# A change to a kernel

A Trainium2 kernel in raw Bass. Each change is traced through the code before it is run; then its result is given, and at the end why.

## The inputs

The reference program's inputs, by name, type and shape:

~~~text
x: float32 [32, 64, 256]
ctx_2048: float32 [32, 64, 256]
mask_BxS2_bf1: bool [32, 64]
L0_xattn_ln1_w: float32 [256]
L0_xattn_ln1_b: float32 [256]
L0_xattn_q_w: float32 [256, 256]
L0_xattn_q_b: float32 [256]
L0_xattn_k_w: float32 [256, 256]
L0_xattn_k_b: float32 [256]
L0_xattn_v_w: float32 [256, 256]
L0_xattn_v_b: float32 [256]
L0_xattn_cproj_w: float32 [256, 256]
L0_xattn_cproj_b: float32 [256]
L0_xattn_ln2_w: float32 [256]
L0_xattn_ln2_b: float32 [256]
L0_xattn_fc_w: float32 [256, 1024]
L0_xattn_fc_b: float32 [1024]
L0_xattn_proj_w: float32 [1024, 256]
L0_xattn_proj_b: float32 [256]
~~~

## The kernel

This version passes the check below. Parts that the changes do not touch are left out, as marked.

~~~python
from contextlib import ExitStack
import numpy as np
import concourse.bass as bass
from concourse import mybir
F32 = mybir.dt.float32
F32R = mybir.dt.float32r
BF16 = mybir.dt.bfloat16
U8 = mybir.dt.uint8
ALU = mybir.AluOpType
ACT = mybir.ActivationFunctionType
AX = mybir.AxisListType
P = 128
B, S, D, H = 32, 64, 256, 16
HD = D // H
INNER = 4 * D
N = B * S
KC = D // P
MB = INNER // P
GT = 256
TT = GT // P
G = N // GT
# ... lines 22 to 25 left out
MASKED = -(2.0 ** 100)
PARTS = 3
Q_SLOTS = (0, 0, 0, 1, 1, 2)
K_SLOTS = (0, 1, 2, 0, 1, 0)
MASK_ROW = HD * len(Q_SLOTS)
# ... lines 31 to 37 stand in the diff
def head_pos(h):
    return (h % 8) * 2 + h // 8
class Group:
    def __init__(self, j, c):
        self.j, self.c = j, c
        self.slot = c % 2
    def count(self, per_group, k=0):
        const = per_group * self.c + k
        if isinstance(self.j, int):
            return 2 * per_group * self.j + const
        return self.j * (2 * per_group) + const
    def loads(self, per_load, before=0):
        const = per_load * (self.c // 2 + 1 - before)
        if isinstance(self.j, int):
            return per_load * self.j + const
        return self.j * per_load + const
    def start(self):
        return self.count(GT)
def wait(eng, sem, value):
    if isinstance(value, int) and value <= 0:
        return
    eng.wait_ge(sem, value)
def build(nc, x, ctx_t, mask, cols, cproj_b, proj_b, q_w, k_w, v_w, cproj_w, fc_w, proj_w, out):
# ... lines 61 to 63 left out
    out_rows = out.rearrange("(t p) d -> p t d", p=P)
    with ExitStack() as stack:
# ... lines 66 to 72 left out
        w_raw = {n: sb(f"w_raw_{n}", [P, KC, D]) for n in names}
        w_hi = {n: sb(f"w_hi_{n}", [P, KC, D], F32R) for n in names}
        w_lo = {n: sb(f"w_lo_{n}", [P, KC, D], F32R) for n in names}
        fc_raw = sb("fc_raw", [P, KC, INNER])
        fc_hi = sb("fc_hi", [P, KC, INNER], F32R)
        fc_lo = sb("fc_lo", [P, KC, INNER], F32R)
        proj_raw = sb("proj_raw", [P, MB, D])
        proj_hi = sb("proj_hi", [P, MB, D], F32R)
        proj_lo = sb("proj_lo", [P, MB, D], F32R)
        col = sb("col", [P, N_COLS])
        q_bias = sb("q_bias", [P, KC])
        fc_bias = sb("fc_bias", [P, MB])
# ... lines 85 to 124 left out
        hb = [sb(f"hb{s}", [P, TT, D]) for s in range(2)]
# ... lines 126 to 140 left out
        bank5 = psum("bank5", [P, 2, 256])
# ... lines 142 to 144 left out
        w_loaded = {n: sem(f"w_loaded_{n}") for n in ("q", "k", "v", "c", "fc", "proj")}
# ... lines 146 to 150 left out
        q_stacked = [sem(f"q_stacked{s}") for s in range(2)]
        k_stacked = [sem(f"k_stacked{s}") for s in range(2)]
        stored = [sem(f"stored{s}") for s in range(2)]
# ... lines 154 to 158 left out
        stacks_set = [sem(f"stacks_set{s}") for s in range(2)]
# ... lines 160 to 162 left out
        w_high = sem("w_high")
        w_split = sem("w_split")
        bias_summed = sem("bias_summed")
        bias_ready = sem("bias_ready")
# ... lines 167 to 172 left out
        shifted = sem("shifted")
# ... lines 174 to 177 left out
        mlp_made = sem("mlp_made")
        k_lead = sem("k_lead")
        k_second = sem("k_second")
        q_lead = sem("q_lead")
        q_second = sem("q_second")
# ... lines 183 to 203 left out
        k_left = sem("k_left")
        q_left = sem("q_left")
# ... lines 206 to 212 left out
        y_made = sem("y_made")
        ctx_high = sem("ctx_high")
        ctx_split = sem("ctx_split")
        rs1_made = sem("rs1_made")
        rs2_made = sem("rs2_made")
        xb_made = sem("xb_made")
        hb_made = sem("hb_made")
        k_third = sem("k_third")
        q_third = sem("q_third")
        o_split = sem("o_split")
        block = stack.enter_context(nc.Block())
        def set_stack(eng, s, stacks, word):
            eng.memset(stacks[s][MASK_ROW:P, :, :].rearrange("p h t -> p (h t)").bitcast(F32), word) \
               .then_inc(stacks_set[s], 1)
        def first_full(c):
            return c.c == 0 and isinstance(c.j, int)
        def late(g):
            return isinstance(g.j, int) and g.count(1) >= G - 2
        def fc_bank(g, m):
            return (bank5, bank6)[m % 2] if late(g) else (bank4, bank5)[m % 2]
        def mlp_out(g, t):
# ... lines 234 to 253 stand in the diff
                for k in range(PARTS):
                    sp.wait_ge(made[k], g.count(1, 1))
                    for n in range(len(slots)):
                        if slots[n] == k:
                            sp.dma_start(stacks[g.slot][HD * n:HD * (n + 1), :, :]
                                         .rearrange("r (h m) t -> r h (m t)", m=KC),
                                         part[name, k][:].rearrange("p m t -> p (m t)")) \
                              .then_inc(stacked[g.slot], 16)
            def stack_mask(g):
                sp.dma_start(k_stack[g.slot][MASK_ROW:MASK_ROW + 1, :, :],
                             mask_row[0:1, bass.ds(g.start(), GT)].unsqueeze(1).broadcast_to([1, H, GT])) \
                  .then_inc(k_stacked[g.slot], 16)
            def stack_k(g):
                stack_up(g, "k", K_SLOTS, k_stack, k_stacked, (k_lead, k_second, k_third))
            def stack_q(g):
                stack_up(g, "q", Q_SLOTS, q_stack, q_stacked, (q_lead, q_second, q_third))
            def first_step(a):
                stack_k(a)
                sp.wait_ge(stacks_set[0], 1)
# ... lines 273 to 296 stand in the diff
                sp.dma_start(x_in[g.slot][:], x_rows[:, bass.ds(g.count(TT), TT), :]).then_inc(x_loaded[g.slot], 16)
            def load_ctx(g):
                wait(sp, ctx_split, g.count(1, -1))
                sp.dma_start(ctx_in[g.slot][:],
                             ctx_v[:, :, bass.ds(g.start(), GT)]).then_inc(ctx_loaded[g.slot], 16)
            def load_w(name, dst, w):
                sp.dma_start(dst[:], w.rearrange("(k p) n -> p k n", p=P)).then_inc(w_loaded[name], 16)
            load_ctx(Group(0, 0))
            load_w("k", w_raw["k"], k_w)
            load_x(Group(0, 0))
            load_w("v", w_raw["v"], v_w)
            sp.dma_start(col[:], cols[:, :]).then_inc(col_loaded, 16)
            load_w("q", w_raw["q"], q_w)
            sp.dma_start(mask_u8[:], mask.rearrange("(a n) -> a n", a=1)).then_inc(mask_loaded, 16)
            load_w("c", w_raw["c"], cproj_w)
            sp.dma_start(cb_rows[:], cproj_b.rearrange("(a n) -> a n", a=1).broadcast_to([P, D])).then_inc(rows_loaded, 16)
            load_w("fc", fc_raw, fc_w)
            sp.dma_start(pb_rows[:], proj_b.rearrange("(a n) -> a n", a=1).broadcast_to([P, D])).then_inc(rows_loaded, 16)
            load_ctx(Group(0, 1))
# ... lines 316 to 332 stand in the diff
        def _(pool):
            gp = nc.gpsimd
            gp.memset(ident[:], 0.0).then_inc(idents_zeroed, 1)
            gp.memset(ident_b[:], 0.0).then_inc(idents_zeroed, 1)
            gp.memset(power[:], -0.5)
# ... lines 338 to 348 left out
            def rest_of_ctx(a):
                pool.wait_ge(ctx_loaded[a.slot], a.loads(16))
                wait(pool, v_made, a.count(1))
                pool.wait_ge(ctx_high, a.count(1, 1))
                gp.tensor_tensor(ctx_lo[:], ctx_in[a.slot][:], ctx_hi[:].bitcast(F32),
                                 ALU.subtract).then_inc(ctx_split, 1)
            def scale_1(a):
                pool.wait_ge(var1_made, a.count(1, 1))
                wait(pool, z_made, a.count(1))
                gp.tensor_tensor(rs1[:], ve1[:], power[:], ALU.pow).then_inc(rs1_made, 1)
            def x_and_bias(a):
                pool.wait_ge(x_loaded[a.slot], a.loads(16))
                wait(pool, hid_made, a.count(2, -2))
# ... lines 362 to 410 stand in the diff
                if not (isinstance(g.j, int) and g.c == 0):
                    wait(pool, stacked[before.slot], before.loads(per_load))
                gp.tensor_tensor(part[n, 2][:], rest[n][:], part[n, 1][:], ALU.subtract).then_inc(made, 1)
            def row_scale(g, p):
                pool.wait_ge(var2_made, g.count(2, p + 1))
                gp.tensor_tensor(rs2[:, p:p + 1], ve2[:, p:p + 1], power[:, 0:1], ALU.pow).then_inc(rs2_made, 1)
            def keep_hidden(g, p):
                pool.wait_ge(hid_made, g.count(2, p + 1))
                if p == 0:
                    wait(pool, y_made, g.count(1, -1))
                gp.tensor_tensor(hb[g.slot][:, p, :], hid[:, p, :], pb_rows[:], ALU.add).then_inc(hb_made, 1)
            def rest_of_o(g, p):
# ... lines 423 to 429 stand in the diff
            def fetch_table(func):
                sc.activation(table_scratch[:], power[0:1, 0:1], func)
            def lead(g, n, made, bank, bias, stacked, per_load, first):
                act.wait_ge(made, g.count(1, 1))
                before = Group(g.j, g.c - 1)
                if not (isinstance(g.j, int) and g.c == 0):
                    wait(act, stacked[before.slot], before.loads(per_load))
                for m in range(KC):
                    last = sc.activation(part[n, 0][:, m, :], bank[:, m, :], ACT.Identity, bias=bias[:, m:m + 1])
                last.then_inc(first, 1)
            def second(g, n, left, made):
                act.wait_ge(left, g.count(1, 1))
                sc.copy(part[n, 1][:], rest[n][:]).then_inc(made, 1)
            def keep_maxima(g, p):
                act.wait_ge(n_turned, g.count(2, p + 1))
                wait(act, shifted, g.count(4, 2 * p))
                sc.copy(n_t[:], n_t_ps).then_inc(n_kept, 1)
            def exp(g, p):
                wait(act, weighed, g.count(2, p - 1))
                for s in range(2):
                    act.wait_ge(shifted, g.count(4, 2 * p + s + 1))
                    sc.activation(probs[p][:, 4 * s:4 * s + 4, :, :],
                                  scores[:, s, :].rearrange("p (h b q) -> p h b q", h=4, b=2),
                                  ACT.Exp, scale=SCALE).then_inc(exped, 1)
            def o_lead(g, p):
                act.wait_ge(o_made, g.count(2, p + 1))
                wait(act, projected, g.count(2, p))
                sc.copy(o_hi[:], o[:]).then_inc(o_high, 1)
            def chunk(g, m):
                act.wait_ge(fc_made, g.count(4, m + 1))
                for h in range(2):
                    last = sc.activation(gelu[:, 2 * m + h, :], fc_bank(g, m)[:, h, :], ACT.Gelu_apprx_tanh,
                                         bias=fc_bias[:, 2 * m + h:2 * m + h + 1])
                last.then_inc(gelued, 1)
            def high(dst, src, count):
                sc.copy(dst[:], src[:]).then_inc(count, 1)
            def high_of_ctx(a):
                act.wait_ge(ctx_loaded[a.slot], a.loads(16))
                wait(act, v_made, a.count(1))
                high(ctx_hi, ctx_in[a.slot], ctx_high)
            def high_of_z2(c):
                act.wait_ge(z2_turned, c.count(1, 1))
                wait(act, fc_made, c.count(4))
                high(z2_hi, bank0, z2_high)
            def keep_even_v(a, zeroed=False):
# ... lines 475 to 477 left out
                wait(act, weighed, a.count(2, -2))
                for par in range(2):
                    last = sc.copy(
                        v_bd[a.slot][S * par:S * par + S, :, :, par, :]
# ... lines 482 to 484 left out
            def high_of_z(a):
                act.wait_ge(z_turned, a.count(1, 1))
                wait(act, q_made, a.count(1))
                high(z_hi, bank1, z_high)
            def lead_k(a):
# ... lines 490 to 495 stand in the diff
                high_of_ctx(a)
                act.wait_ge(w_loaded["q"], 16)
                act.wait_ge(col_loaded, 16)
                for k in range(KC):
                    w1 = col[:, COLS["ln1_w"] + k:COLS["ln1_w"] + k + 1]
                    last = sc.activation(w_hi["q"][:, k, :], w_raw["q"][:, k, :], ACT.Copy, scale=w1)
                last.then_inc(w_high, 1)
                act.wait_ge(w_loaded["v"], 16)
# ... lines 504 to 575 stand in the diff
            def rest_of_w(name, count):
                dve.wait_ge(w_high, count)
                ve.tensor_tensor(w_lo[name][:], w_raw[name][:], w_hi[name][:].bitcast(F32),
                                 ALU.subtract).then_inc(w_split, 1)
            def carry_wait():
                ve.memset(wait_carrier[:], 0.0)
            def maxima(g, p):
                dve.wait_ge(scored, g.count(2, p + 1))
                ve.reduce_max(mx[:], scores[:, :, :].rearrange("p s (h k) -> p (s h) k", k=S),
                              AX.X).then_inc(maxed, 1)
                dve.wait_ge(maxed, g.count(2, p + 1))
                wait(dve, n_turned, g.count(2, p))
                ve.tensor_scalar(n_parts[:, 0, :], mx[:], -1.0, None, ALU.mult).then_inc(n_lead, 1)
                dve.wait_ge(n_lead, g.count(2, p + 1))
                ve.scalar_tensor_tensor(n_rest[:], mx[:], -1.0, n_parts[:, 0, :],
                                        ALU.mult, ALU.subtract).then_inc(n_left, 1)
                dve.wait_ge(n_left, g.count(2, p + 1))
                ve.tensor_copy(n_parts[:, 1, :], n_rest[:]).then_inc(n_second, 1)
                dve.wait_ge(n_second, g.count(2, p + 1))
                ve.tensor_tensor(n_parts[:, 2, :], n_rest[:], n_parts[:, 1, :], ALU.subtract).then_inc(n_split, 1)
            def hidden(g, p):
# ... lines 597 to 599 left out
                wait(dve, hb_made, g.count(2, p - 1))
                ve.tensor_tensor(hid[:, p, :], bank[:, 0, :], xb[g.slot][:, p, :], ALU.add).then_inc(hid_made, 1)
                dve.wait_ge(hid_made, g.count(2, p + 1))
                ve.bn_stats(st2[:, p, :], hid[:, p, :]).then_inc(st2_made, 1)
            def variance2(g, p):
                dve.wait_ge(st2_made, g.count(2, p + 1))
                carry_wait()
                ve.bn_aggr(mv2[:, p, :], st2[:, p, :]).then_inc(mv2_made, 1)
                dve.wait_ge(mv2_made, g.count(2, p + 1))
                ve.tensor_scalar(ve2[:, p:p + 1], mv2[:, p, 1:2], EPS, None, ALU.add).then_inc(var2_made, 1)
            def normal2(g, p):
                dve.wait_ge(rs2_made, g.count(2, p + 1))
                wait(dve, z2_turned, g.count(1))
                ve.tensor_scalar(z2[:, p, :], hid[:, p, :], mv2[:, p, 0:1], rs2[:, p:p + 1],
                                 ALU.subtract, ALU.mult).then_inc(z2_made, 1)
# ... lines 615 to 621 left out
            def outputs(g, p):
# ... lines 623 to 627 left out
            def output(c):
                dve.wait_ge(mlp_made, c.count(1, 1))
                dve.wait_ge(hb_made, c.count(2, 2))
                wait(dve, stored[c.slot], c.loads(16, before=1))
                ve.tensor_tensor(y[c.slot][:], (bank4 if late(c) else bank6)[:], hb[c.slot][:], ALU.add).then_inc(y_made, 1)
            def parts_of(g, m):
# ... lines 634 to 639 left out
            def stats1(a):
                dve.wait_ge(x_loaded[a.slot], a.loads(16))
                for t in range(TT):
                    last = ve.bn_stats(st1[:, t, :], x_in[a.slot][:, t, :])
                last.then_inc(st1_made, 1)
            def variance1(a):
# ... lines 646 to 652 left out
            def normal1(a):
# ... lines 654 to 659 left out
            def left_k(a):
                left(a, "k", k_lead, bank0, col[:, COLS["k_b"]:COLS["k_b"] + KC], k_third, k_left)
            def left_q(a):
                left(a, "q", q_lead, bank1, q_bias, q_third, q_left)
            def keep_odd_v(a):
# ... lines 665 to 672 left out
            def rest_of_z(a):
                dve.wait_ge(z_high, a.count(1, 1))
                wait(dve, q_made, a.count(1))
                ve.tensor_tensor(z_lo[:], bank1[:], z_hi[:].bitcast(F32), ALU.subtract).then_inc(z_split, 1)
            def rest_of_ctx(a):
                dve.wait_ge(ctx_high, a.count(1, 1))
                wait(dve, v_made, a.count(1))
                ve.tensor_tensor(ctx_lo[:], ctx_in[a.slot][:], ctx_hi[:].bitcast(F32),
                                 ALU.subtract).then_inc(ctx_split, 1)
            def rest_of_z2(c):
                dve.wait_ge(z2_high, c.count(1, 1))
                wait(dve, fc_made, c.count(4))
                ve.tensor_tensor(z2_lo[:], bank0[:], z2_hi[:].bitcast(F32), ALU.subtract).then_inc(z2_split, 1)
            def first_step(a):
# ... lines 687 to 693 left out
                ve.memset(ones_bd[:], 0.0).then_inc(ones_zeroed, 1)
                dve.wait_ge(ones_zeroed, 1)
                for w in range(2):
                    ve.memset(ones_bd[S * w:S * w + S, w, :], 1.0).then_inc(ones_ready, 1)
                normal1(a)
                dve.wait_ge(w_high, 2)
                for k in range(KC):
                    w1 = col[:, COLS["ln1_w"] + k:COLS["ln1_w"] + k + 1]
                    last = ve.scalar_tensor_tensor(w_lo["q"][:, k, :], w_raw["q"][:, k, :], w1,
                                                   w_hi["q"][:, k, :].bitcast(F32), ALU.mult, ALU.subtract)
                last.then_inc(w_split, 1)
                left_k(a)
                rest_of_z(a)
                rest_of_w("v", 3)
                dve.wait_ge(bias_summed, 1)
                ve.tensor_tensor(q_bias[:], bank7[:, 0, 0, 0:KC], col[:, COLS["q_b"]:COLS["q_b"] + KC],
                                 ALU.add).then_inc(bias_ready, 1)
# ... lines 711 to 804 stand in the diff
            def three_pass(out_ap, a_hi, a_lo, b_hi, b_lo, first, last):
                mm(out_ap, a_hi, b_hi, start=first, stop=False, skip_group_check=True)
                mm(out_ap, a_lo, b_hi, start=False, stop=False, skip_group_check=True)
                return mm(out_ap, a_hi, b_lo, start=False, stop=last, skip_group_check=True)
            def by_feature(bank, name, r_hi, r_lo):
                for m in range(KC):
                    cols_m = slice(P * m, P * m + P)
                    for k in range(KC):
                        last = three_pass(bank[:, m, :], w_hi[name][:, k, cols_m], w_lo[name][:, k, cols_m],
# ... lines 814 to 820 left out
            def score(g, p):
                wait(pe, exped, g.count(4, 2 * p))
# ... lines 823 to 888 left out
            def make_v(a, t):
# ... lines 890 to 900 left out
            def turn_z(a):
                pe.wait_ge(z_made, a.count(1, 1))
                wait(pe, hid_made, a.count(2, -3))
                turn(bank1, z).then_inc(z_turned, 1)
# ... lines 905 to 907 left out
            def make_q(a):
                pe.wait_ge(z_split, a.count(1, 1))
                by_feature(bank1, "q", z_hi, z_lo).then_inc(q_made, 1)
# ... lines 911 to 917 left out
            def first_step(a):
# ... lines 919 to 930 left out
                pe.wait_ge(w_loaded["c"], 16)
# ... lines 932 to 935 left out
                last.then_inc(bias_summed, 1)
            def first_score(g):
                pe.wait_ge(k_stacked[g.slot], g.loads(16 * LOADS_K))
                pe.wait_ge(q_stacked[g.slot], g.loads(16 * LOADS_Q))
# ... lines 940 to 947 left out
            def mlp_chunks(c, chunks):
                for m in chunks:
                    pe.wait_ge(g_split, c.count(4, m + 1))
                    for t in range(TT):
                        last = mlp(c, m, t)
                return last
            def share_of_fc_bias(blocks):
# ... lines 955 to 984 stand in the diff
                project(b, 1, a)
                pe.wait_ge(w_split, 7)
            def full_step(a, b, c):
                turn_maxima(b, 0)
                if not first_full(c):
                    make_k(a)
                shift(b, 0)
                make_v(a, 0)
# ... lines 993 to 997 left out
                pe.wait_ge(k_left, a.count(1, 1))
# ... lines 999 to 1016 left out
                mlp_chunks(c, (2, 3)).then_inc(mlp_made, 1)
            def last_attention(b, c):
# ... lines 1019 to 1026 left out
                shift(b, 1)
                pe.wait_ge(y_made, c.count(1))
                fc_chunk(c, 1)
                weigh(b, 1)
                for m in (2, 3):
# ... lines 1032 to 1040 stand in the diff
                pe.wait_ge(z2_split, c.count(1, 1))
                for m in range(FC_CHUNKS):
                    if m >= 2:
                        pe.wait_ge(gelued, c.count(4, m - 1))
                    fc_chunk(c, m)
                pe.wait_ge(y_made, c.count(1))
                for t in range(TT):
                    for m in range(FC_CHUNKS):
# ... lines 1049 to 1064 stand in the diff
    from concourse.bass_utils import run_bass_kernel_spmd
    def by_partition(name):
        return np.asarray(inputs["L0_xattn_" + name]).reshape(-1, P).T
    def head_minor(w):
        halves = w.reshape(*w.shape[:-1], KC, P // HD, HD)
# ... lines 1070 to 1089 left out
~~~

## The check

Each version is built for the chip and then run in the instruction-level simulator with its race detector on. The run must end, and the outputs must be finite and agree with the reference within bounds. A version can fail by a data race, a semaphore race, a deadlock, NaN or inf, wrong values, a read of memory that it has not written, or a refusal by the build. The simulator fills memory that was never written with NaN and refuses most reads of bytes that still belong to an earlier tile. The race detector takes semaphore waits and drains, with what follows from them, as order. Queue order serves between TensorE's matmuls and transposes, except in the row-tile case below; on another engine it does not order a compute instruction's write after an earlier compute instruction's read, whatever the distance. It also counts as data races, when nothing orders them, two engines on one PSUM bank and 32-partition quadrant, reads included; two matmuls from different row tiles of one tiling mode into one bank and quadrant; and two Pool instructions in which different Q7 cores both read or both write the same 16 partitions, the cores being counted from each operand's start partition. A wait on an engine's compute instruction covers its earlier compute instructions. Most reads of SBUF or PSUM bytes last written under another tensor's name are refused, padding included.

## Change 1, to the kernel above

~~~diff
--- before.py
+++ after.py
@@ -31,7 +31,6 @@
 LOADS_Q = len(Q_SLOTS)
 LOADS_K = len(K_SLOTS) + 1
 FC_CHUNKS = MB // 2
-LOOPED = False
 PAIR_OF_ONES = float(np.array([0x3F803F80], np.uint32).view(np.float32)[0])
 COLS = {"ln1_w": 0, "ln1_b": 2, "q_b": 4, "k_b": 6, "v_b": 8, "ln2_w": 10, "ln2_b": 12, "fc_b": 14}
 N_COLS = 14 + MB
@@ -234,20 +233,17 @@
             if late(g) and g.count(1) == G - 1 and t:
                 return bank7[:, 0, :, :].rearrange("p k t -> p (k t)")
             return (bank4 if late(g) else bank6)[:, t, :]
-        def run_steps(eng, first_step, step, first=3, last=G - 2):
+        def run_steps(eng, first_step, second_step, full_step, last_attention, last_mlp):
             first_step(Group(0, 0))
-            step(Group(0, 1), Group(0, 0), None)
-            for i in range(1, first):
-                step(Group(0, i + 1), Group(0, i), Group(0, i - 1))
-            if LOOPED:
-                with eng.Fori(0, (last - first + 1) // 2) as j:
-                    for c in range(2):
-                        step(Group(j, c + first + 1), Group(j, c + first), Group(j, c + first - 1))
-            else:
-                for i in range(first, last + 1):
-                    step(Group(0, i + 1), Group(0, i), Group(0, i - 1))
-            for i in range(last + 1, G + 1):
-                step(Group(0, i + 1) if i + 1 < G else None, Group(0, i) if i < G else None, Group(0, i - 1))
+            second_step(Group(0, 1), Group(0, 0))
+            for i in range(2, 2 + (G - 3) % 2):
+                full_step(Group(0, i + 1), Group(0, i), Group(0, i - 1))
+            start = 2 + (G - 3) % 2
+            with eng.Fori(0, (G - 1 - start) // 2) as j:
+                for c in range(2):
+                    full_step(Group(j, start + c + 1), Group(j, start + c), Group(j, start + c - 1))
+            last_attention(Group(0, G - 1), Group(0, G - 2))
+            last_mlp(Group(0, G - 1))
         @block.sync
         def _(sp):
             def stack_up(g, name, slots, stacks, stacked, made):
@@ -273,24 +269,25 @@
                 sp.wait_ge(mask_ready, 1)
                 stack_mask(a)
                 stack_q(a)
-            def step(a, b, c, ahead=True):
-                if a is not None:
-                    if c is None:
-                        sp.wait_ge(stacks_set[1], 2)
-                    wait(sp, shifted, a.count(4, -4))
-                    stack_mask(a)
-                    stack_k(a)
-                    if ahead:
-                        load_x(Group(a.j, a.c + 1))
-                        load_ctx(Group(a.j, a.c + 1))
-                    stack_q(a)
-                if c is not None and b is not None:
-                    sp.wait_ge(y_made, c.count(1, 1))
-                    sp.dma_start(out_rows[:, bass.ds(c.count(TT), TT), :], y[c.slot][:]).then_inc(stored[c.slot], 16)
-                if b is None:
-                    for t in range(TT):
-                        sp.wait_ge(y_made, c.count(1, 1 + t))
-                        sp.dma_start(out_rows[:, c.count(TT, t), :], y[c.slot][:, t, :]).then_inc(stored[c.slot], 16)
+            def second_step(a, b):
+                stack_k(a)
+                sp.wait_ge(stacks_set[1], 1)
+                stack_mask(a)
+                load_x(Group(0, 2))
+                load_ctx(Group(0, 2))
+                stack_q(a)
+            def store(c):
+                sp.wait_ge(y_made, c.count(1, 1))
+                sp.dma_start(out_rows[:, bass.ds(c.count(TT), TT), :], y[c.slot][:]).then_inc(stored[c.slot], 16)
+            def full_step(a, b, c, ahead=True):
+                sp.wait_ge(shifted, a.count(4, -4))
+                stack_mask(a)
+                stack_k(a)
+                if ahead:
+                    load_x(Group(a.j, a.c + 1))
+                    load_ctx(Group(a.j, a.c + 1))
+                stack_q(a)
+                store(c)
             def load_x(g):
                 wait(sp, z_made, g.count(1, -1))
                 wait(sp, xb_made, g.count(1, -1))
@@ -316,17 +313,17 @@
             load_x(Group(0, 1))
             load_w("proj", proj_raw, proj_w)
             first_step(Group(0, 0))
-            step(Group(0, 1), Group(0, 0), None)
-            if LOOPED:
-                with sp.Fori(0, (G - 4) // 2) as j:
-                    for c in range(2):
-                        step(Group(j, c + 2), Group(j, c + 1), Group(j, c))
-            else:
-                for i in range(1, G - 3):
-                    step(Group(0, i + 1), Group(0, i), Group(0, i - 1))
-            for i in range(G - 3, G + 1):
-                step(Group(0, i + 1) if i + 1 < G else None, Group(0, i) if i < G else None, Group(0, i - 1),
-                     ahead=i + 2 < G)
+            second_step(Group(0, 1), Group(0, 0))
+            with sp.Fori(0, (G - 4) // 2) as j:
+                for c in range(2):
+                    full_step(Group(j, c + 2), Group(j, c + 1), Group(j, c))
+            full_step(Group(0, G - 2), Group(0, G - 3), Group(0, G - 4))
+            full_step(Group(0, G - 1), Group(0, G - 2), Group(0, G - 3), ahead=False)
+            store(Group(0, G - 2))
+            last = Group(0, G - 1)
+            for t in range(TT):
+                sp.wait_ge(y_made, last.count(1, 1 + t))
+                sp.dma_start(out_rows[:, last.count(TT, t), :], y[last.slot][:, t, :]).then_inc(stored[last.slot], 16)
             sp.wait_ge(stored[0], 16 * (G // 2))
             sp.wait_ge(stored[1], 16 * (G // 2 - 1 + TT))
         @block.gpsimd
@@ -362,49 +359,59 @@
                 gp.tensor_tensor(xb[a.slot][:], x_in[a.slot][:],
                                  c_bias[:].unsqueeze(1).broadcast_to([P, TT, D]), ALU.add).then_inc(xb_made, 1)
             def set_stacks(s, before):
-                pool.wait_ge(before, 1 + s)
+                pool.wait_ge(before, 1)
                 set_stack(gp, s, k_stack, 0.0)
                 set_stack(gp, s, q_stack, PAIR_OF_ONES)
                 pool.wait_ge(stacks_set[s], 2)
+            def third_k(a):
+                third(a, "k", k_second, k_stacked, 16 * LOADS_K, k_third)
+            def third_q(a):
+                third(a, "q", q_second, q_stacked, 16 * LOADS_Q, q_third)
             def first_step(a):
                 set_select()
                 pool.wait_ge(idents_ready, 2)
                 scale_1(a)
                 set_stacks(0, rs1_made)
-                third(a, "k", k_second, k_stacked, 16 * LOADS_K, k_third)
+                third_k(a)
                 gp.memset(v_bd[0][:], 0.0).then_inc(v_zeroed, 1)
+                scale_1(Group(0, 1))
                 gp.memset(v_bd[1][:], 0.0).then_inc(v_zeroed, 1)
-                third(a, "q", q_second, q_stacked, 16 * LOADS_Q, q_third)
-            def step(a, b, c):
-                if a is not None:
-                    if c is not None and not first_full(c):
-                        rest_of_ctx(a)
-                    scale_1(a)
-                if c is None:
-                    set_stacks(1, rs1_made)
-                    pool.wait_ge(bias_ready, 2)
-                    x_and_bias(b)
-                if c is not None:
-                    if b is not None:
-                        row_scale(c, 0)
-                        row_scale(c, 1)
-                    keep_hidden(c, 0)
-                    keep_hidden(c, 1)
-                if a is not None:
-                    third(a, "k", k_second, k_stacked, 16 * LOADS_K, k_third)
-                    x_and_bias(a)
-                if b is not None and c is not None:
-                    rest_of_o(b, 0)
-                if a is not None:
-                    third(a, "q", q_second, q_stacked, 16 * LOADS_Q, q_third)
-                if b is not None:
-                    if c is None:
-                        rest_of_o(b, 0)
-                        rest_of_ctx(Group(0, 2))
-                    rest_of_o(b, 1)
-                if b is not None and a is None:
-                    row_scale(b, 0)
-                    row_scale(b, 1)
+                third_q(a)
+                set_stacks(1, q_third)
+            def second_step(a, b):
+                third_k(a)
+                pool.wait_ge(bias_ready, 2)
+                x_and_bias(b)
+                third_q(a)
+                x_and_bias(a)
+                rest_of_o(b, 0)
+                rest_of_ctx(Group(0, 2))
+                rest_of_o(b, 1)
+            def full_step(a, b, c):
+                if not first_full(c):
+                    rest_of_ctx(a)
+                scale_1(a)
+                row_scale(c, 0)
+                row_scale(c, 1)
+                keep_hidden(c, 0)
+                keep_hidden(c, 1)
+                third_k(a)
+                x_and_bias(a)
+                rest_of_o(b, 0)
+                third_q(a)
+                rest_of_o(b, 1)
+            def last_attention(b, c):
+                row_scale(c, 0)
+                row_scale(c, 1)
+                keep_hidden(c, 0)
+                keep_hidden(c, 1)
+                rest_of_o(b, 0)
+                rest_of_o(b, 1)
+                row_scale(b, 0)
+                row_scale(b, 1)
+            def last_mlp(c):
+                keep_hidden(c, 0)
+                keep_hidden(c, 1)
             def third(g, n, second, stacked, per_load, made):
                 pool.wait_ge(second, g.count(1, 1))
                 before = Group(g.j, g.c - 1)
@@ -423,7 +430,7 @@
                 pool.wait_ge(o_high, g.count(2, p + 1))
                 wait(pool, projected, g.count(2, p))
                 gp.tensor_tensor(o_lo[:], o[:], o_hi[:].bitcast(F32), ALU.subtract).then_inc(o_split, 1)
-            run_steps(pool, first_step, step)
+            run_steps(pool, first_step, second_step, full_step, last_attention, last_mlp)
         @block.scalar
         def _(act):
             sc = nc.scalar
@@ -490,6 +497,10 @@
                 lead(a, "k", k_made, bank0, col[:, COLS["k_b"]:COLS["k_b"] + KC], k_stacked, 16 * LOADS_K, k_lead)
             def lead_q(a):
                 lead(a, "q", q_made, bank1, q_bias, q_stacked, 16 * LOADS_Q, q_lead)
+            def second_k(a):
+                second(a, "k", k_left, k_second)
+            def second_q(a):
+                second(a, "q", q_left, q_second)
             def first_step(a):
                 act.wait_ge(w_loaded["k"], 16)
                 high(w_hi["k"], w_raw["k"], w_high)
@@ -504,72 +515,79 @@
                 high(w_hi["v"], w_raw["v"], w_high)
                 lead_k(a)
                 high_of_z(a)
-                second(a, "k", k_left, k_second)
+                second_k(a)
                 act.wait_ge(bias_ready, 1)
                 lead_q(a)
                 high_of_ctx(Group(0, 1))
-                second(a, "q", q_left, q_second)
+                second_q(a)
                 keep_even_v(a, zeroed=True)
+            def second_step(a, b):
+                lead_k(a)
+                high_of_z(a)
+                second_k(a)
+                act.wait_ge(w_loaded["c"], 16)
+                high(w_hi["c"], w_raw["c"], w_high)
+                act.wait_ge(w_loaded["fc"], 16)
+                for k in range(KC):
+                    w2 = col[:, COLS["ln2_w"] + k:COLS["ln2_w"] + k + 1]
+                    sc.activation(fc_hi[:, k, :], fc_raw[:, k, :], ACT.Copy, scale=w2).then_inc(w_high, 1)
+                lead_q(a)
+                second_q(a)
+                act.wait_ge(w_loaded["proj"], 16)
+                high(proj_hi, proj_raw, w_high)
                 act.wait_ge(idents_ready, 2)
-            def step(a, b, c):
-                if a is not None and c is not None and not first_full(c):
+                fetch_table(ACT.Exp)
+                keep_maxima(b, 0)
+                exp(b, 0)
+                keep_even_v(a, zeroed=True)
+                keep_maxima(b, 1)
+                exp(b, 1)
+                o_lead(b, 0)
+                high_of_ctx(Group(0, 2))
+                o_lead(b, 1)
+            def full_step(a, b, c):
+                if not first_full(c):
                     high_of_ctx(a)
-                if b is not None:
-                    fetch_table(ACT.Exp)
-                if c is None:
-                    act.wait_ge(w_loaded["c"], 16)
-                    high(w_hi["c"], w_raw["c"], w_high)
-                    act.wait_ge(w_loaded["fc"], 16)
-                    for k in range(KC):
-                        w2 = col[:, COLS["ln2_w"] + k:COLS["ln2_w"] + k + 1]
-                        sc.activation(fc_hi[:, k, :], fc_raw[:, k, :], ACT.Copy, scale=w2).then_inc(w_high, 1)
-                    lead_k(a)
-                    act.wait_ge(w_loaded["proj"], 16)
-                    high(proj_hi, proj_raw, w_high)
-                if b is not None:
-                    keep_maxima(b, 0)
-                if a is not None and c is not None:
-                    lead_k(a)
-                if b is not None:
-                    exp(b, 0)
-                if a is not None:
-                    high_of_z(a)
-                    second(a, "k", k_left, k_second)
-                if a is None:
-                    high_of_z2(c)
-                if b is not None:
-                    keep_maxima(b, 1)
-                if c is None:
-                    lead_q(a)
-                    second(a, "q", q_left, q_second)
-                elif a is not None:
-                    high_of_z2(c)
-                if b is not None:
-                    exp(b, 1)
-                if c is not None:
-                    fetch_table(ACT.Gelu_apprx_tanh)
-                if a is not None:
-                    keep_even_v(a, zeroed=c is None)
-                if a is not None and c is not None:
-                    lead_q(a)
-                if c is not None:
-                    if first_full(c):
-                        act.wait_ge(bias_ready, 3)
-                    chunk(c, 0)
-                if a is not None and c is not None:
-                    second(a, "q", q_left, q_second)
-                if b is not None:
-                    o_lead(b, 0)
-                if c is not None:
-                    chunk(c, 1)
-                    chunk(c, 2)
-                if c is None:
-                    high_of_ctx(Group(0, 2))
-                if b is not None:
-                    o_lead(b, 1)
-                if c is not None:
-                    chunk(c, 3)
-            run_steps(act, first_step, step)
+                fetch_table(ACT.Exp)
+                keep_maxima(b, 0)
+                lead_k(a)
+                exp(b, 0)
+                high_of_z(a)
+                second_k(a)
+                keep_maxima(b, 1)
+                high_of_z2(c)
+                exp(b, 1)
+                fetch_table(ACT.Gelu_apprx_tanh)
+                keep_even_v(a)
+                lead_q(a)
+                if first_full(c):
+                    act.wait_ge(bias_ready, 3)
+                chunk(c, 0)
+                second_q(a)
+                o_lead(b, 0)
+                chunk(c, 1)
+                chunk(c, 2)
+                o_lead(b, 1)
+                chunk(c, 3)
+            def last_attention(b, c):
+                fetch_table(ACT.Exp)
+                keep_maxima(b, 0)
+                exp(b, 0)
+                high_of_z2(c)
+                keep_maxima(b, 1)
+                exp(b, 1)
+                fetch_table(ACT.Gelu_apprx_tanh)
+                chunk(c, 0)
+                o_lead(b, 0)
+                chunk(c, 1)
+                chunk(c, 2)
+                o_lead(b, 1)
+                chunk(c, 3)
+            def last_mlp(c):
+                high_of_z2(c)
+                for m in range(FC_CHUNKS):
+                    chunk(c, m)
+            run_steps(act, first_step, second_step, full_step, last_attention, last_mlp)
         @block.vector
         def _(dve):
             ve = nc.vector
@@ -711,94 +729,94 @@
                 dve.wait_ge(mask_loaded, 16)
                 ve.tensor_scalar(mask_row[:], mask_u8[:], 1.0, -MASKED, ALU.subtract,
                                  ALU.mult).then_inc(mask_ready, 1)
+                stats1(Group(0, 1))
+                variance1(Group(0, 1))
                 left_q(a)
                 rest_of_ctx(Group(0, 1))
+                normal1(Group(0, 1))
                 dve.wait_ge(v_zeroed, 2)
                 keep_odd_v(a)
                 dve.wait_ge(bias_summed, 2)
                 dve.wait_ge(rows_loaded, 32)
                 ve.tensor_tensor(c_bias[:], bank5[:, 0, :], cb_rows[:], ALU.add).then_inc(bias_ready, 1)
-            def step(a, b, c):
-                if a is not None:
-                    stats1(a)
-                if a is not None:
-                    variance1(a)
-                if c is None:
-                    rest_of_w("c", 4)
-                    for k in range(KC):
-                        w2 = col[:, COLS["ln2_w"] + k:COLS["ln2_w"] + k + 1]
-                        dve.wait_ge(w_high, 5 + k)
-                        ve.scalar_tensor_tensor(fc_lo[:, k, :], fc_raw[:, k, :], w2, fc_hi[:, k, :].bitcast(F32),
-                                                ALU.mult, ALU.subtract).then_inc(w_split, 1)
-                    maxima(b, 0)
-                if c is not None and b is not None:
-                    hidden(c, 1)
-                if a is not None:
-                    normal1(a)
-                if c is not None and b is not None:
-                    variance2(c, 1)
-                if a is not None:
-                    left_k(a)
-                if c is not None and b is not None:
-                    normal2(c, 0)
-                    normal2(c, 1)
-                if a is None:
-                    rest_of_z2(c)
-                if b is None:
-                    output(Group(0, c.c - 1))
-                if c is None:
-                    rest_of_z(a)
-                if b is not None:
-                    maxima(b, 1)
-                if a is not None and c is not None:
-                    rest_of_z(a)
-                if c is None:
-                    left_q(a)
-                if b is not None:
-                    outputs(b, 0)
-                if c is not None and a is not None:
-                    rest_of_z2(c)
-                if a is not None:
-                    keep_odd_v(a)
-                if c is None:
-                    dve.wait_ge(bias_summed, 3)
-                    ve.tensor_tensor(fc_bias[:], bank5[:, 1, 0:MB], col[:, COLS["fc_b"]:COLS["fc_b"] + MB],
-                                     ALU.add).then_inc(bias_ready, 1)
-                    dve.wait_ge(w_high, 7)
-                    ve.tensor_tensor(proj_lo[:], proj_raw[:], proj_hi[:].bitcast(F32),
-                                     ALU.subtract).then_inc(w_split, 1)
-                elif a is not None:
-                    left_q(a)
-                if b is not None and a is None:
-                    outputs(b, 1)
-                if c is not None:
-                    parts_of(c, 0)
-                    parts_of(c, 1)
-                if a is not None:
-                    outputs(b, 1)
-                if c is not None:
-                    parts_of(c, 2)
-                    parts_of(c, 3)
-                if b is not None:
-                    hidden(b, 0)
-                    variance2(b, 0)
-                if a is not None:
-                    maxima(a, 0)
-                if b is not None and a is None:
-                    hidden(b, 1)
-                    variance2(b, 1)
-                    normal2(b, 0)
-                    normal2(b, 1)
-                if c is not None and a is not None:
-                    output(c)
-                if b is None:
-                    dve.wait_ge(stored[c.slot], c.loads(16, before=1))
-                    for t in range(TT):
-                        dve.wait_ge(mlp_made, c.count(1, 1 + t))
-                        dve.wait_ge(hb_made, c.count(2, 1 + t))
-                        ve.tensor_tensor(y[c.slot][:, t, :], mlp_out(c, t), hb[c.slot][:, t, :],
-                                         ALU.add).then_inc(y_made, 1)
-            run_steps(dve, first_step, step)
+            def second_step(a, b):
+                left_k(a)
+                rest_of_z(a)
+                rest_of_w("c", 4)
+                for k in range(KC):
+                    w2 = col[:, COLS["ln2_w"] + k:COLS["ln2_w"] + k + 1]
+                    dve.wait_ge(w_high, 5 + k)
+                    ve.scalar_tensor_tensor(fc_lo[:, k, :], fc_raw[:, k, :], w2, fc_hi[:, k, :].bitcast(F32),
+                                            ALU.mult, ALU.subtract).then_inc(w_split, 1)
+                left_q(a)
+                maxima(b, 0)
+                dve.wait_ge(w_high, 7)
+                ve.tensor_tensor(proj_lo[:], proj_raw[:], proj_hi[:].bitcast(F32), ALU.subtract).then_inc(w_split, 1)
+                keep_odd_v(a)
+                maxima(b, 1)
+                outputs(b, 0)
+                dve.wait_ge(bias_summed, 3)
+                ve.tensor_tensor(fc_bias[:], bank5[:, 1, 0:MB], col[:, COLS["fc_b"]:COLS["fc_b"] + MB],
+                                 ALU.add).then_inc(bias_ready, 1)
+                outputs(b, 1)
+                hidden(b, 0)
+                variance2(b, 0)
+                maxima(a, 0)
+            def full_step(a, b, c):
+                stats1(a)
+                variance1(a)
+                hidden(c, 1)
+                normal1(a)
+                variance2(c, 1)
+                left_k(a)
+                normal2(c, 0)
+                normal2(c, 1)
+                maxima(b, 1)
+                rest_of_z(a)
+                outputs(b, 0)
+                rest_of_z2(c)
+                keep_odd_v(a)
+                left_q(a)
+                parts_of(c, 0)
+                parts_of(c, 1)
+                outputs(b, 1)
+                parts_of(c, 2)
+                parts_of(c, 3)
+                hidden(b, 0)
+                variance2(b, 0)
+                maxima(a, 0)
+                output(c)
+            def last_attention(b, c):
+                hidden(c, 1)
+                variance2(c, 1)
+                normal2(c, 0)
+                normal2(c, 1)
+                rest_of_z2(c)
+                maxima(b, 1)
+                outputs(b, 0)
+                outputs(b, 1)
+                parts_of(c, 0)
+                parts_of(c, 1)
+                hidden(b, 0)
+                variance2(b, 0)
+                parts_of(c, 2)
+                hidden(b, 1)
+                variance2(b, 1)
+                normal2(b, 0)
+                normal2(b, 1)
+                parts_of(c, 3)
+            def last_mlp(c):
+                rest_of_z2(c)
+                output(Group(0, c.c - 1))
+                for m in range(FC_CHUNKS):
+                    parts_of(c, m)
+                dve.wait_ge(stored[c.slot], c.loads(16, before=1))
+                for t in range(TT):
+                    dve.wait_ge(mlp_made, c.count(1, 1 + t))
+                    dve.wait_ge(hb_made, c.count(2, 1 + t))
+                    ve.tensor_tensor(y[c.slot][:, t, :], mlp_out(c, t), hb[c.slot][:, t, :],
+                                     ALU.add).then_inc(y_made, 1)
+            run_steps(dve, first_step, second_step, full_step, last_attention, last_mlp)
         @block.tensor
         def _(pe):
             mm = nc.tensor.matmul
@@ -955,30 +973,31 @@
                 return column_sums(bank5[:, 1, 0:MB], fc_raw, "ln2_b", blocks)
             def second_step(a, b):
                 make_k(a)
+                turn_z(a)
                 pe.wait_ge(w_loaded["fc"], 16)
                 pe.wait_ge(bias_ready, 2)
                 share_of_fc_bias(range(0, MB // 2))
+                make_q(a)
                 pe.wait_ge(stacks_set[0], 2)
                 first_score(b)
                 make_v(a, 0)
                 share_of_fc_bias(range(MB // 2, 3 * MB // 4))
                 turn_maxima(b, 0)
-                make_v(a, 1)
                 pe.wait_ge(select_set, 1 + PARTS)
                 shift(b, 0)
-                turn_z(a)
+                make_v(a, 1)
                 score(b, 1)
                 pe.wait_ge(v_even_kept, 1)
                 pe.wait_ge(v_odd_kept, 1)
                 pe.wait_ge(ones_ready, 2)
                 weigh(b, 0)
                 turn_maxima(b, 1)
-                make_q(a)
                 shift(b, 1)
                 share_of_fc_bias(range(3 * MB // 4, MB)).then_inc(bias_summed, 1)
                 weigh(b, 1)
                 pe.wait_ge(w_split, 4)
                 project(b, 0, a)
+                pe.wait_ge(stacks_set[1], 2)
                 first_score(a)
                 make_k(Group(0, 2))
                 pe.wait_ge(bias_ready, 3)
@@ -1032,9 +1051,10 @@
                     pe.wait_ge(gelued, c.count(4, m - 1))
                     fc_chunk(c, m)
                 project(b, 0, None)
+                mlp_chunks(c, (0,))
                 pe.wait_ge(gelued, c.count(4, 3))
                 project(b, 1, None)
-                mlp_chunks(c, (0, 1, 2))
+                mlp_chunks(c, (1, 2))
                 turn_z2(b)
                 mlp_chunks(c, (3,)).then_inc(mlp_made, 1)
             def last_mlp(c):
@@ -1049,16 +1069,7 @@
                         pe.wait_ge(g_split, c.count(4, m + 1))
                         last = mlp(c, m, t)
                     last.then_inc(mlp_made, 1)
-            def step(a, b, c):
-                if c is None:
-                    second_step(a, b)
-                elif a is not None:
-                    full_step(a, b, c)
-                elif b is not None:
-                    last_attention(b, c)
-                else:
-                    last_mlp(c)
-            run_steps(pe, first_step, step)
+            run_steps(pe, first_step, second_step, full_step, last_attention, last_mlp)
 _INS = ("x", "ctx_t", "mask", "cols", "cproj_b", "proj_b", "q_w", "k_w", "v_w", "cproj_w", "fc_w", "proj_w")
 def kernel(**inputs):
     import concourse.bacc as bacc
~~~

### Trace

1. The hunks in order.
   - Constants: `LOOPED` is removed.
   - `run_steps` takes five functions, opens with `first_step` and `second_step`, peels some `full_step` calls, runs a `Fori`, then calls `last_attention` and `last_mlp`.
   - SP: `step` is split into `second_step`, `full_step` and `store`. In `second_step`, `stack_k` precedes `stacks_set[1] >= 1` (was 2).
   - SP driver: its own `Fori` over `(G - 4) // 2`, two peeled steps, a tail store.
   - Pool: `set_stacks` waits for 1 instead of `1 + s`. `scale_1(Group(0, 1))` and `set_stacks(1, q_third)` move into `first_step`, and the rest is split.
   - Act: `second_k` and `second_q` are added, and the steps are split and reordered.
   - DVE: `stats1`, `variance1` and `normal1` of group 1 move into `first_step`, and the steps are split.
   - PE: `turn_z(a)` and `make_q(a)` move earlier in `second_step`, and `stacks_set[1] >= 2` is waited before `first_score(a)`. `mlp_chunks` is split in the last attention, and the dispatcher is removed.

2. Schedule of `run_steps`. `N = 2048`, `GT = 256`, so `G = 8`.
   - Before, with `first=3`: step(1,0,None), then `range(1, 3)` gives (2,1,0) and (3,2,1), then i = 3..6 gives (4,3,2) to (7,6,5), then two tail steps.
   - After: `second_step(Group(0, 1), Group(0, 0))`. `(G - 3) % 2` is 1, so `range(2, 3)` gives one call, i = 2: full_step(3,2,1). `start = 3`.
   - The `Fori` makes `(7 - 3) // 2 = 2` trips: j = 0 gives (4,3,2) and (5,4,3); j = 1 gives (6,5,4) and (7,6,5).
   - `last_attention(7,6)` and `last_mlp(7)` follow.
   - The call full_step(2,1,0) is absent. Pool, Act, DVE and PE all take this schedule.

3. Schedule of SP, which does not use `run_steps`. After `second_step(1,0)`, `sp.Fori(0, 2)` calls `full_step(Group(j, c + 2), Group(j, c + 1), Group(j, c))`, which is (2,1,0), (3,2,1), (4,3,2), (5,4,3). Then come (6,5,4) and (7,6,5). SP therefore expects group 2 as `a`, while the four other engines go from 1 to 3.

4. Could group 2 be carried elsewhere on the compute engines? In `second_step`, PE runs `make_k(Group(0, 2))`, Act `high_of_ctx(Group(0, 2))` and Pool `rest_of_ctx(Group(0, 2))`. These are the pre-work that `if not first_full(c)` skips at c = 0. `lead_k(2)`, `third_k(2)`, `stats1(2)` and `scale_1(2)` appear in no printed call. So `k_lead` for group 2 is produced only by a full step that is not called.

5. SP's first loop trip, a = Group(0-valued j, 2).
   - `sp.wait_ge(shifted, a.count(4, -4))` needs 4, which `shift(b, 0)` and `shift(b, 1)` of group 0 can supply.
   - `stack_mask(2)` issues.
   - `stack_k(2)` waits `made[0]`, that is `k_lead`, for `g.count(1, 1) = 3`.
   - Act has incremented `k_lead` once in `first_step` and once in `second_step`, so it stands at 2. The third increment has to come from Act's next `lead_k`.

6. Act after `second_step` enters full_step(3,2,1). `first_full(c)` is false, because c.c is 1. `high_of_ctx(a)` therefore runs first, with a = 3: `act.wait_ge(ctx_loaded[a.slot], a.loads(16))` is slot 1, value 16·(3//2 + 1) = 32.
   - `ctx_loaded[1]` received 16 from the prelude's `load_ctx(Group(0, 1))`.
   - The next increment is `load_ctx(Group(a.j, a.c + 1))` with a = 2 in SP's `full_step`, after `stack_k(a)`.
   - That call sits behind the `k_lead >= 3` wait of step 5, and `lead_k(3)` sits behind Act's own wait here.
   - The cycle is Act on SP and SP on Act.

7. Could another engine break the cycle? Pool in full_step(3,2,1) opens with `rest_of_ctx(3)`, which waits for the same 32. DVE opens with `stats1(3)`: `x_loaded[1] >= 32`. The prelude's `load_x(Group(0, 1))` gave 16, and group 3's load also sits behind SP's `stack_k(2)`. No printed line on PE increments `k_lead` or `ctx_loaded`. The cycle stays closed.

8. Does something in the reordered opening fail earlier? Stacks of slot 1: `stack_k(1)` now runs before `stacks_set[1]`. It writes rows 0 to 95 (`HD * 6`), and the memset writes `MASK_ROW:P`, rows 96 to 127, so the bytes are disjoint. `stack_mask` writes row 96 after `stacks_set[1] >= 1`, and Pool increments first for `k_stack`. The ones of `q_stack[1]` are covered for the reader by `pe.wait_ge(stacks_set[1], 2)` before `first_score(a)`.

9. Bank 1: `turn_z(1)` now comes early and overwrites q of group 0. It waits `z_made >= 2`, and `normal1(1)` on DVE follows `left_q(0)`. `left_q` is handed `q_lead`, Act's count, though the body of `left` is left out. A wait on an engine's compute instruction covers its earlier compute instructions, so DVE's read is covered, and Act's read too if `left` waits that count. `make_q(1)` waits `z_split` for group 1, which `rest_of_z` raises.

10. Does the opening itself stop? `normal1(1)` presumably needs `rs1_made` 2 (its lines are left out). Pool's `scale_1(Group(0, 1))` waits `var1_made >= 2` and `z_made >= 1`, both from earlier DVE work. It follows `third_k(0)`, fed by Act's `second_k(0)` and DVE's `left_k(0)`. `set_stacks(1, q_third)` waits Pool's own count of 1. DVE's `w_high` thresholds 4, 5, 6, 7 match Act's order c, fc, fc, proj. No printed wait here lacks a producer.

11. The remaining hunks (last attention, tail store) lie after the stop. SP's final `stored[1]` target is 16·(4 − 1 + 2) = 80, which matches three whole stores and two halves.

12. Weighing. The omission of full_step(2,1,0) from the shared schedule, against SP's own schedule that has it, is certain on every ordering. SP would stay at `k_lead >= 3` while Act stays at `ctx_loaded[1] >= 32`, even if all of `second_step` completes. An unordered pair in the opening is possible only in unprinted lines. The forecast is a deadlock.

Verdict before the run: it deadlocks (chance of passing: 3 in 100).

### Result

The version deadlocked.

~~~text
DeadlockException: Deadlock detected!
simulate(): machine quiescent with 13 timeline(s) still parked — deadlock:
  Core 0: SP waits for ACT, ACT waits for SP.
  The program has branches, so an instruction said to be still to come may never run.
  Core 0: SP is stuck at I-136 (DMACopy, kernel.py:254): k_lead (Sem145) is 2 and must be >= 3. ACT I-611 (Activation, kernel.py:445) would add 1, but comes 7 instructions after I-602, where ACT is stuck; 2 more instructions would add to it.
  Core 0: ACT is stuck at I-602 (EventSemaphore, just before kernel.py:472): ctx_loaded1 (Sem112) is 16 and must be >= 32. SP I-162 (DMACopy, kernel.py:297) would add 16, but comes 11 instructions after I-136, where SP is stuck; 1 more instruc
~~~

## Trying a fix

Steps 2 to 7 found it: `run_steps` never calls full_step(2,1,0). So SP holds at `k_lead` 2, needing 3, and ACT at `ctx_loaded1` 16, needing 32. A repair must supply that call on all four compute engines; SP's own schedule already has it. The message's tail is cut.

~~~diff
--- before.py
+++ after.py
@@ -237,5 +237,5 @@
             first_step(Group(0, 0))
             second_step(Group(0, 1), Group(0, 0))
-            for i in range(2, 2 + (G - 3) % 2):
+            for i in range(1, 2 + (G - 3) % 2):
                 full_step(Group(0, i + 1), Group(0, i), Group(0, i - 1))
             start = 2 + (G - 3) % 2
~~~

The peeled calls become i = 1 and 2, the `Fori` still starts at 3, and full steps cover groups 2 to 7 once each, as on SP. `first_full` then holds in a peeled call with an integer `j`, so its skips and the `bias_ready` wait apply. The printed full-step orders match the old ones. The risk is a race that the stop hid, in the loop, the reordered opening or the last attention, where left-out lines matter. Chance of passing: 85 in 100.

The patched version passed the check.

The run confirms that the one changed bound removes the stop and that the check found no fault in the reordered opening, the loop or the last attention; it tried the hunks only together, and the patched version was not run on a chip. The patch cures the fault and gives up no part of the change. The only waits that it brings are those of the restored full step.

## Why change 1 failed

What decides the case is the code's own semaphore counts: a count written with `g.count` assumes that every group before the one it counts to has raised the semaphore, and one written with `g.loads` every earlier group of that slot. Act left out group 2, so SP's wait for that group's `k_lead` stays short, and the load that would raise `ctx_loaded[1]` to 32 stands behind that wait. Before the change `step` ran over `range(1, first)` with `first=3`, which included step(2,1,0) on the four compute engines, as on SP.

On a chip (not run) the same two waits would never be met; the Trainium skill's page "Debugging Trainium Hangs" lists unsatisfiable semaphore waits as a cause of hangs.

The trace in hindsight. No second fault was named, and none showed. Steps 2 and 3 decided it by writing out both schedules, and steps 5 and 6 then named the exact waits; their counts match the message.

Step 9 rested on the left-out body of `left`, and step 10 presumed the left-out lines of `normal1`. The stop at group 2 shows that the opening let SP and Act through to it. It settles nothing after the stop; the patched version keeps those opening lines and passed.

To carry over. When a shared driver of steps is rewritten and one engine keeps its own schedule, write out the list of groups for each from the real constants and compare them call by call, the first step after the special opening above all.
